# A change to a kernel

A Trainium2 kernel in raw Bass. Each change is traced through the code before it is run; then its result is given, and at the end why.

## The inputs

From the reference program:

~~~python
kernel_name = 'mk_prb_d2_jaxref_r8_64ac61'
~~~

The reference program's inputs, by name, type and shape:

~~~text
L0_attn_hidden_states: float32 [4, 256, 256]
L0_attn_q_a_w: float32 [192, 256]
L0_attn_q_a_ln_w: float32 [192]
L0_attn_q_b_w: float32 [3072, 192]
L0_attn_kv_a_w: float32 [128, 256]
L0_attn_kv_a_ln_w: float32 [64]
L0_attn_kv_b_w: float32 [4096, 64]
L0_attn_o_w: float32 [256, 2048]
L0_ffn_router_w: float32 [256, 8]
L0_ffn_w1: float32 [8, 256, 1024]
L0_ffn_w2: float32 [8, 512, 256]
L0_ffn_w_gate: float32 [256, 1024]
L0_ffn_w_up: float32 [256, 1024]
L0_ffn_w_down: float32 [1024, 256]
L1_attn_Wq: float32 [256, 256]
L1_attn_Wk: float32 [256, 256]
L1_attn_Wv: float32 [256, 256]
L1_attn_Wo: float32 [256, 256]
L1_ffn_w_gate_up: float32 [2048, 256]
L1_ffn_w_proj: float32 [256, 1024]
~~~

## The kernel

This version passes the check below. Parts that the changes do not touch are left out, as marked.

~~~python
from contextlib import ExitStack
import numpy as np
import concourse.bass as bass
from concourse import mybir
ALU = mybir.AluOpType
ACT = mybir.ActivationFunctionType
AX = mybir.AxisListType
F32 = mybir.dt.float32
F32R = mybir.dt.float32r
BF16 = mybir.dt.bfloat16
P = 128
B, S, D = 4, 256, 256
T = B * S
NT = T // P
KD = D // P
CH = 512
NC = T // CH
H0, NOPE, ROPE, VD, QL, CKV = 16, 128, 64, 128, 192, 64
PAIRS = H0 // 2
SCALE0 = (NOPE + ROPE) ** -0.5
E, INTER, SHARED = 8, 512, 1024
ES = SHARED // INTER
TILES = 2 * T // P + E - 1
JI = INTER // P
H1, DH1 = 16, 16
# ... lines 26 to 33 left out
K_PE, K_NOPE, K_KB, K_VB, K_OW, K_END = 0, 512, 1024, 1152, 1408, 1920
# ... lines 35 to 63 left out
class Layers:
    def __init__(self, nc, ctx, dram):
        self.nc, self.ctx, self.dram, self.spent = nc, ctx, dram, []
    def sb(self, name, shape, dt=F32, ctx=None):
        return (ctx or self.ctx).enter_context(self.nc.sbuf_tensor(name, shape, dt))
    def within(self, name, shape, dt, words, start=None):
        return self.nc.alloc_sbuf_tensor_at(name, shape, dt, offset=(start or self.large) + 4 * words)
    def ps(self, name, shape, dt=F32, ctx=None):
        return (ctx or self.ctx).enter_context(self.nc.psum_tensor(name, shape, dt))
    def sem(self, name, ctx=None):
        sem = self.nc.alloc_semaphore(name)
        if ctx:
            ctx.callback(self.spent.append, sem)
        return sem
# ... lines 78 to 81 left out
class Norm:
    def __init__(self, L, tag, ctx, xn, tp, landed=None):
        self.L, self.xn, self.tp, self.landed = L, xn, tp, landed
# ... lines 85 to 89 left out
        self.mv_ready, self.std_ready, self.xn_ready, self.turned, self.hi_ready, self.lo_ready = (
            L.sem(f"{name}_{tag}", ctx) for name in (
                "mv_ready", "std_ready", "xn_ready", "turned", "xt_hi_ready", "xt_lo_ready"))
    def vector(self, dve):
        nc, XR, half = self.L.nc, self.L.XR, NT // NC
        nc.vector.memset(self.eps[:], LN_EPS).then_inc(self.mv_ready, 1)
        for c in range(NC):
# ... lines 97 to 100 left out
            for t in range(c * half, (c + 1) * half):
                dve.wait_ge(self.mv_ready, c * half + t + 2)
# ... lines 103 to 111 left out
        for g in range(NC * KD):
            dve.wait_ge(self.hi_ready, g + 1)
            k, c = g % KD, g // KD
            nc.vector.tensor_sub(self.L.XTl[:, k, c * CH:(c + 1) * CH], self.tp[g][:],
                                 self.L.XTh[:, k, c * CH:(c + 1) * CH]).then_inc(self.lo_ready, 1)
    def scalar(self, act):
        nc, half = self.L.nc, NT // NC
        for c in range(NC):
            ts = slice(c * half, (c + 1) * half)
            act.wait_ge(self.mv_ready, 1 + 2 * half * (c + 1))
            nc.scalar.activation(self.std[:, ts], self.mv[:, ts, 1], ACT.Sqrt, bias=self.eps[:]).then_inc(
                self.std_ready, 1)
        for g in range(NC * KD):
            k, c = g % KD, g // KD
            act.wait_ge(self.turned, g + 1)
            nc.scalar.copy(self.L.XTh[:, k, c * CH:(c + 1) * CH], self.tp[g][:]).then_inc(self.hi_ready, 1)
# ... lines 128 to 137 left out
    nc.tensor.matmul(out, wh, xh, start=start, stop=False, skip_group_check=True)
    nc.tensor.matmul(out, wh, xl, start=False, stop=False, skip_group_check=True)
    return nc.tensor.matmul(out, wl, xh, start=False, stop=stop, skip_group_check=True)
def first_projection(L):
    nc = L.nc
    CN = L.consts
    with ExitStack() as ctx:
# ... lines 145 to 157 left out
        ks = L.sb("ks", [P, NT, ROPE], ctx=ctx)
# ... lines 159 to 171 left out
        chosen, counted = L.sem("chosen", ctx), L.sem("counted", ctx)
        with nc.Block() as block:
            @block.sync
            def _(sp):
                for c in range(NC):
                    ts = slice(c * NT // NC, (c + 1) * NT // NC)
                    sp.dma_start(L.XR[:, ts, :], L.dram["x"].rearrange("(t p) d -> p t d", p=P)[:, ts, :]).then_inc(
                        norm.landed[c], 16)
                sp.dma_start(L.consts[:], L.dram["consts"]).then_inc(L.consts_landed, 16)
                sp.dma_start(wa[:], L.dram["wa"].rearrange("(k p) n -> p k n", p=P)).then_inc(wa_landed, 16)
                sp.dma_start(lnw[:], L.dram["lnw"].partition_broadcast(P)).then_inc(fn_landed, 16)
                sp.dma_start(FN[:], L.dram["first_consts"]).then_inc(fn_landed, 16)
                sp.dma_start(L.pk[:], L.dram["pairs"][0]).then_inc(L.pk_landed, 16)
                sp.dma_start(R.consts[:], L.dram["route_consts"]).then_inc(R.landed, 16)
                sp.wait_ge(cleared, 1)
                sp.dma_start(L.xs.rearrange("(p n) d -> p n d", n=TILES),
                             zero[:].unsqueeze(1).broadcast_to([P, TILES, D])).then_inc(L.xs_clear, 16)
                sp.wait_ge(L.xs_clear, 16)
            @block.tensor
            def _(pe):
# ... lines 192 to 220 left out
            def _(act):
                norm.scalar(act)
                act.wait_ge(wa_landed, 16)
                nc.scalar.copy(wah[:], wa[:]).then_inc(wa_hi, 1)
                for t in range(NT):
                    act.wait_ge(projected, t + 1)
                    nc.scalar.copy(A[:, t, :], pa[t % 4][:, 0:NA]).then_inc(copied, 1)
                    if t:
                        act.wait_ge(squared, t)
                    nc.scalar.activation(sq[:, 0:QL], pa[t % 4][:, 0:QL], ACT.Square,
                                         accum_out=ssq[:, 0, t:t + 1]).then_inc(q_squared, 1)
                    act.wait_ge(q_squared, t + 1)
                    nc.scalar.activation(sq[:, 0:CKV], pa[t % 4][:, QL:QL + CKV], ACT.Square,
                                         accum_out=ssq[:, 1, t:t + 1]).then_inc(squared, 1)
                    if t % 4 == 3:
                        ts = slice(t - 3, t + 1)
                        act.wait_ge(squared, t + 1)
                        act.wait_ge(chain, 1)
                        nc.scalar.activation(rms[:, 0, ts], ssq[:, 0, ts], ACT.Sqrt, scale=1.0 / QL, bias=eps[:])
                        nc.scalar.activation(rms[:, 1, ts], ssq[:, 1, ts], ACT.Sqrt, scale=1.0 / CKV,
                                             bias=eps[:]).then_inc(rms_ready, 1)
                dst = [L.q0h, L.q1s, L.keh, L.koh]
                for g in range(8):
                    c, j = g // 4, g % 4
                    act.wait_ge(turned, g + 1)
                    nc.scalar.copy(dst[j][:, c * CH:(c + 1) * CH], tp[j][:]).then_inc(hi_ready, 1)
            @block.vector
            def _(dve):
# ... lines 249 to 291 left out
                def latents_lo(g):
# ... lines 293 to 297 left out
                    else:
                        dst = (L.q0h, L.q0l) if j == 0 else (L.keh, L.kel) if j == 2 else (L.koh, L.kol)
                        nc.vector.tensor_sub(dst[1][:, cs], tp[j][:], dst[0][:, cs]).then_inc(lo_ready, 1)
# ... lines 301 to 316 left out
            def _(pool):
                def tab(c0, a, b):
                    v = FN[:, c0:c0 + 128].rearrange("p (s d) -> p s d", s=2)[:, :, a:b]
                    return v.unsqueeze(1).broadcast_to([P, B // NC, 2, b - a])
                def tiles(ap):
                    return ap.rearrange("p (b s) d -> p b s d", s=2)
                pe0, hf = QL + CKV, ROPE // 2
                pool.wait_ge(fn_landed, 32)
                for c in range(NC):
                    ts = slice(4 * c, 4 * c + 4)
                    pool.wait_ge(copied, 4 * c + 4)
                    nc.gpsimd.tensor_mul(tiles(kc[:, ts]), tiles(A[:, ts, pe0:pe0 + ROPE]),
                                         tab(F_COST, 0, ROPE)).then_inc(turned_pe, 1)
                    nc.gpsimd.tensor_mul(tiles(ks[:, ts, 0:hf]), tiles(A[:, ts, pe0 + hf:pe0 + ROPE]),
                                         tab(F_SINT, 0, hf)).then_inc(turned_pe, 1)
                    nc.gpsimd.tensor_mul(tiles(ks[:, ts, hf:ROPE]), tiles(A[:, ts, pe0:pe0 + hf]),
                                         tab(F_SINT, hf, ROPE)).then_inc(turned_pe, 1)
                    pool.wait_ge(turned_pe, 5 * c + 3)
                    nc.gpsimd.tensor_add(TT[:, ts, 320:384], kc[:, ts], ks[:, ts]).then_inc(turned_pe, 1)
                    nc.gpsimd.tensor_add(TT[:, ts, 384:448], kc[:, ts], ks[:, ts]).then_inc(turned_pe, 1)
class Routing:
    PARTS = 10
    def __init__(self, L, ctx):
        self.L = L
# ... lines 341 to 345 left out
        self.before = L.sb("before", [P, NT, E], ctx=ctx)
# ... lines 347 to 353 left out
    def part(self, dve, i):
        L, v = self.L, self.L.nc.vector
        r0, r1, r2, r3, rv, before, total = (self.r0[:], self.r1[:], self.r2[:], self.r3[:], self.rv, self.before,
                                             self.total)
# ... lines 358 to 397 left out
def latent_attention(L):
    nc = L.nc
    CN = L.consts
    with ExitStack() as ctx:
# ... lines 402 to 406 left out
        wvh = [L.sb(f"wvh{i}", [P, 2, D], F32R, ctx=ctx) for i in range(3)]
        wvl = [L.sb(f"wvl{i}", [P, 2, D], F32R, ctx=ctx) for i in range(3)]
# ... lines 409 to 425 left out
        x_ps = [L.ps(f"x_ps{i}", [P, CH], ctx=ctx) for i in range(2)]
        sem = lambda name: L.sem(name, ctx)
        aux_done, scaled = sem("aux_done"), sem("scaled")
        w_hi, w_lo, pe_hi, pe_lo = sem("w_hi"), sem("w_lo"), sem("pe_hi"), sem("pe_lo")
# ... lines 430 to 433 left out
        U = PAIRS * B * 2
# ... lines 435 to 442 left out
        def wait(eng, s, v):
            if v > 0:
                eng.wait_ge(s, v)
        with nc.Block() as block:
            @block.sync
            def _(sp):
                for p in range(PAIRS):
                    wait(sp, w_lo, 2 * p)
                    wait(sp, pe_lo, p)
                    if p:
                        sp.dma_start(pk[:], L.dram["pairs"][p]).then_inc(pk_landed, 16)
                    if p < E - SPARE:
                        sp.dma_start(L.raw1[:, p], L.dram["w1"][p].rearrange("(k p) n -> p k n", p=P)).then_inc(
                            L.raw_landed, 16)
                sp.wait_ge(q_lo, 4 * PAIRS)
                for e in range(E - SPARE, E):
                    sp.dma_start(L.raw1[:, e], L.dram["w1"][e].rearrange("(k p) n -> p k n", p=P)).then_inc(
                        L.raw_landed, 16)
            @block.tensor
            def _(pe):
                def aux(n):
                    p, i = n // AUX, n % AUX
                    out = x_ps[n % 2]
                    if n >= 2 and i in (2, 3):
                        pe.wait_ge(w_lo, 2 * p + i - 1)
# ... lines 468 to 483 left out
                    else:
                        c, j = piece(i)
                        if i == 2:
                            pe.wait_ge(w_lo, 2 * p + 1)
                            pe.wait_ge(pe_lo, p + 1)
                        x, m = slice(c * CH, (c + 1) * CH), slice(j * P, (j + 1) * P)
                        wh, wl = wqh[p % 2], wql[p % 2]
# ... lines 491 to 526 left out
                def output(u):
                    p, b, h = u // 8, u % 8 // 2, u % 2
                    pe.wait_ge(cx_lo, u + 1)
                    if b == 0 and h == 0:
                        pe.wait_ge(w_lo, 2 * p + 2)
# ... lines 532 to 550 left out
            def _(dve):
# ... lines 552 to 561 left out
                def invert(u):
                    dve.wait_ge(exped, u + 1)
                    wait(dve, normed, u - 1)
                    nc.vector.reciprocal(rs[u % 2][:], sums[u % 2][:]).then_inc(inverted, 1)
# ... lines 566 to 579 left out
                def aux_scale(n):
# ... lines 581 to 585 left out
                    src = x_ps[n % 2][:].rearrange("p (b s) -> p b s", b=2)
                    tab = CN[:, (C_COSE, C_COSO, C_SINQ)[j]:][:, 0:S].unsqueeze(1).broadcast_to([P, 2, S])
                    if j == 2:
                        b = 2 * p + c
                        wait(dve, q_added, 2 * b - 2)
                        nc.vector.tensor_mul(bt[b % 2][:].rearrange("p (b s) -> p b s", b=2), src, tab).then_inc(scaled, 1)
                    else:
                        a = 4 * p + 2 * c + j
                        wait(dve, q_lo, a - 1)
                        nc.vector.tensor_mul(qt[a % 2][:].rearrange("p (b s) -> p b s", b=2), src, tab).then_inc(scaled, 1)
                def aux_fold_lo(n):
# ... lines 597 to 599 left out
                    dve.wait_ge(w_hi, 2 * p + i + 1)
                    if i == 0:
                        src = x_ps[n % 2][:, 0:4 * CKV].rearrange("p (k h c) -> p k h c", k=2, h=2)
                        hi = wqh[p % 2][:, :, 0:4 * CKV].rearrange("p k (j c) -> p k j c", c=CKV)[:, :, 0:4:3, :]
                        lo = wql[p % 2][:, :, 0:4 * CKV].rearrange("p k (j c) -> p k j c", c=CKV)[:, :, 0:4:3, :]
                        nc.vector.tensor_sub(lo, src, hi).then_inc(w_lo, 1)
                    else:
                        src = x_ps[n % 2][:].rearrange("p (h d) -> p h d", h=2)
                        wait(dve, out_done, 8 * (p - 2))
                        nc.vector.tensor_sub(wvl[p % 3][:], src, wvh[p % 3][:]).then_inc(w_lo, 1)
# ... lines 610 to 626 left out
            def _(act):
# ... lines 628 to 644 left out
                def probs_hi(u):
                    act.wait_ge(turned, u + 1)
                    wait(act, mixed, u - 1)
                    nc.scalar.copy(pth[u % 2][:], t_ps[u % 2][:, 0:3 * P]).then_inc(pt_hi, 1)
                def context_hi(u):
                    act.wait_ge(mixed, u + 1)
                    wait(act, out_done, u - 1)
                    nc.scalar.copy(cxh[u % 2][:], c_ps[:, u % 2, :]).then_inc(cx_hi, 1)
                def rotary_hi(p):
                    act.wait_ge(pk_landed, 16 * (p + 1))
                    wait(act, scaled, 6 * (p - 1))
                    hi = wqh[p % 2][:, :, CKV:3 * CKV]
                    src = pk[:, K_PE:K_PE + 512].rearrange("p (k c) -> p k c", k=2)
                    nc.scalar.copy(hi, src[:, :, 0:P])
                    nc.scalar.copy(wqh[p % 2][:, :, 2 * P:3 * P], src[:, :, P:2 * P]).then_inc(pe_hi, 1)
                def fold_hi(n):
                    p, i = n // AUX, n % AUX
                    if i == 0:
                        act.wait_ge(aux_done, n + 1)
                        wait(act, scaled, 6 * (p - 1))
                        src = x_ps[n % 2][:, 0:4 * CKV].rearrange("p (k h c) -> p k h c", k=2, h=2)
                        hi = wqh[p % 2][:, :, 0:4 * CKV].rearrange("p k (j c) -> p k j c", c=CKV)[:, :, 0:4:3, :]
                        nc.scalar.copy(hi, src).then_inc(w_hi, 1)
                    elif i == 1:
                        act.wait_ge(aux_done, n + 1)
                        wait(act, out_done, 8 * (p - 2))
                        src = x_ps[n % 2][:].rearrange("p (h d) -> p h d", h=2)
                        nc.scalar.copy(wvh[p % 3][:], src).then_inc(w_hi, 1)
                def queries_hi(n):
                    p, i = n // AUX, n % AUX
                    if i >= 2 and piece(i)[1] != 2:
# ... lines 676 to 679 left out
                        nc.scalar.copy(qh[p % 2][:, j, c * CH:(c + 1) * CH], qt[a % 2][:]).then_inc(q_hi, 1)
# ... lines 681 to 697 left out
            def _(pool):
                for p in range(PAIRS):
                    pool.wait_ge(pe_hi, p + 1)
                    wait(pool, scaled, 6 * (p - 1))
                    src = pk[:, K_PE:K_PE + 512].rearrange("p (k c) -> p k c", k=2)
# ... lines 703 to 705 left out
                    for a in range(4 * p, 4 * p + 4):
# ... lines 707 to 716 left out
                        nc.gpsimd.tensor_sub(ql[p % 2][:, j, c * CH:(c + 1) * CH], qt[a % 2][:],
                                             qh[p % 2][:, j, c * CH:(c + 1) * CH]).then_inc(q_lo, 1)
# ... lines 719 to 726 left out
class Ternary:
    W = 512
# ... lines 729 to 732 left out
    def __init__(self, L, ctx):
        self.L, self.nc = L, L.nc
        W, NG = self.W, self.NG
# ... lines 736 to 780 left out
    def load(self, sp, n):
        L = self.L
        if n >= 2:
            sp.wait_ge(self.signed, n - 1)
        dst = self.wf[n % 2][:]
        if n < self.RG // 2:
            dst = dst.rearrange("p (r d) -> p r d", r=2)
            src = L.dram["w_gate_up"][2 * n * P:(2 * n + 2) * P, :].rearrange("(r p) d -> p r d", p=P)
        else:
            r, h = (n - self.RG // 2) // 2, (n - self.RG // 2) % 2
            src = L.dram["w_proj"][r * P:(r + 1) * P, h * self.W:(h + 1) * self.W]
        sp.dma_start(dst, src).then_inc(self.landed[n % 2], 16)
# ... lines 793 to 849 left out
    def place(self, act, n):
        nc, L = self.nc, self.L
        act.wait_ge(self.turned, n + 1)
        src = self.tp[n % 2]
        if n < self.RG // 2:
            dst = L.wg[:, :, 2 * n * P:(2 * n + 2) * P].rearrange("p k (r c) -> p r k c", r=2)
            src = src.rearrange("p (r k c) -> p r k c", r=2, k=KD)
# ... lines 857 to 862 left out
def routed_experts(L, tern):
    nc = L.nc
    IDENT = L.consts[:, C_ID:C_ID + P]
    with ExitStack() as ctx:
# ... lines 867 to 883 left out
        sem = lambda name: L.sem(name, ctx)
# ... lines 885 to 891 left out
        def wait(eng, s, v):
            if v > 0:
                eng.wait_ge(s, v)
# ... lines 895 to 900 left out
        with nc.Block() as block:
            @block.sync
            def _(sp):
                def shared(e):
                    for dst, src in ((L.shared1, "w1"), (L.shared2, "w2")):
                        sp.dma_start(dst[e][:], L.dram[src][E + e].rearrange("(k p) n -> p k n", p=P)).then_inc(
                            L.shared_landed[e], 16)
                sp.wait_ge(L.scattered, 16 * 2 * NT)
                for i in range(-2, TILES + 3):
                    if i + 2 < TILES:
                        wait(sp, x_turned, i + 1)
                        sp.dma_start(xg[i % 2][:], L.xs[(i + 2) * P:(i + 3) * P, :]).then_inc(x_landed[i % 2], 16)
                    if 0 <= i < TILES:
                        wait(sp, w2_lo, i - 1)
                        w2 = L.dram["w2"][bass.ds(expert(sp, i), 1)].rearrange("e (k p) n -> p (e k) n", p=P)
                        sp.dma_start(raw2[i % 2][:], w2).then_inc(w2_landed[i % 2], 16)
                    if i == TILES:
                        sp.wait_ge(w1_lo, 2 * TILES)
                        shared(0)
                    if i >= 3:
                        sp.wait_ge(y_ready, i - 2)
                        sp.dma_start(L.ys[(i - 3) * P:(i - 2) * P, :], y[:]).then_inc(L.y_stored, 16)
                    if 0 <= i < TILES:
                        for n in tern.loads(i):
                            tern.load(sp, n)
                for e in range(1, ES):
                    shared(e)
            @block.tensor
            def _(pe):
# ... lines 930 to 973 left out
            def _(act):
                act.wait_ge(L.raw_landed, 16 * E)
                def split_w1(i, h, e):
                    wait(act, (g_done, u_done)[h], i - 1)
                    m = slice(h * INTER, (h + 1) * INTER)
                    nc.scalar.copy(w1h[i % 2][:, :, m].unsqueeze(1), L.raw1[:, bass.ds(e, 1), :, m]).then_inc(w1_hi, 1)
                def split_w2(i):
                    act.wait_ge(w2_landed[i % 2], 16 * (i // 2 + 1))
                    wait(act, down_done, i - 1)
                    nc.scalar.copy(w2h[i % 2][:], raw2[i % 2][:]).then_inc(w2_hi, 1)
                def turned_x(i):
                    act.wait_ge(x_turned, i + 1)
                    wait(act, u_done, i - 1)
                    nc.scalar.copy(xgh[i % 2][:], tx_ps[:]).then_inc(x_hi, 1)
# ... lines 988 to 991 left out
                def turned_a(i):
                    act.wait_ge(a_turned, i + 1)
                    wait(act, down_done, i - 1)
                    nc.scalar.copy(ath[i % 2][:], ta_ps[:]).then_inc(a_hi, 1)
# ... lines 996 to 1014 left out
            def _(dve):
# ... lines 1016 to 1052 left out
            def _(pool):
                for i in range(TILES):
                    pool.wait_ge(w2_hi, i + 1)
                    nc.gpsimd.tensor_sub(w2l[i % 2][:], raw2[i % 2][:], w2h[i % 2][:]).then_inc(w2_lo, 1)
                    for k in tern.plan[i]["pool"]:
                        tern.pool_step(pool, k)
def shared_expert(L, tern):
    nc = L.nc
    with ExitStack() as ctx:
        w1, w2 = L.shared1, L.shared2
        w1h, w1l = ([L.sb(f"{name}{e}", [P, KD, 2 * INTER], F32R, ctx=ctx) for e in range(ES)] for name in ("w1h", "w1l"))
        w2h, w2l = ([L.sb(f"{name}{e}", [P, JI, D], F32R, ctx=ctx) for e in range(ES)] for name in ("w2h", "w2l"))
        sg = [L.sb(f"sg{i}", [P, CH], ctx=ctx) for i in range(2)]
        af = [L.sb(f"af{i}", [P, CH], ctx=ctx) for i in range(3)]
        ah, al = (L.within(name, [P, JI, T], F32R, i * JI * T) for i, name in enumerate(("ah", "al")))
        g_ps = [L.ps(f"g_ps{i}", [P, CH], ctx=ctx) for i in range(2)]
        u_ps = [L.ps(f"u_ps{i}", [P, CH], ctx=ctx) for i in range(2)]
        d_ps = [L.ps(f"d_ps{i}", [P, D], ctx=ctx) for i in range(2)]
        sem = lambda name: L.sem(name, ctx)
# ... lines 1072 to 1078 left out
        PC = JI * NC
        def wait(eng, s, v):
            if v > 0:
                eng.wait_ge(s, v)
# ... lines 1083 to 1088 stand in the diff
            @block.tensor
            def _(pe):
                for e in range(ES):
                    if e:
                        pe.wait_ge(w1_lo, 2 * KD * (e + 1))
                    for c in range(NC):
                        for j in range(JI):
                            n = e * PC + c * JI + j
                            x = slice(c * CH, (c + 1) * CH)
                            for ps, free, col in ((g_ps, silued, j), (u_ps, gated, JI + j)):
                                if n == 0:
                                    pe.wait_ge(w1_lo, KD * (1 + (col == JI)))
                                wait(pe, free, n - 1)
                                m = slice(col * P, (col + 1) * P)
# ... lines 1103 to 1109 left out
                    for t in range(NT):
                        n = e * NT + t
                        pe.wait_ge(a_lo, e * PC + JI * (t // 4 + 1))
                        wait(pe, summed, n - 1)
                        x = slice(t * P, (t + 1) * P)
                        for j in range(JI):
                            mm = three(nc, d_ps[n % 2][:], ah[:, j, x], al[:, j, x], w2h[e][:, j, :], w2l[e][:, j, :],
                                       j == 0, j == JI - 1)
# ... lines 1118 to 1122 left out
            def _(act):
                def split_w1(e):
                    act.wait_ge(L.shared_landed[e], 32)
                    for h in range(2):
                        for k in range(KD):
                            m = slice(h * INTER, (h + 1) * INTER)
                            nc.scalar.copy(w1h[e][:, k, m], w1[e][:, k, m]).then_inc(w1_hi, 1)
                def split_w2(e):
                    nc.scalar.copy(w2h[e][:], w2[e][:]).then_inc(w2_hi, 1)
                split_w1(0)
                for e in range(ES):
                    for i in range(PC + 1):
# ... lines 1135 to 1139 left out
                        if i:
# ... lines 1141 to 1143 left out
                            nc.scalar.copy(ah[:, j, c * CH:(c + 1) * CH], af[m % 3][:]).then_inc(a_hi, 1)
# ... lines 1145 to 1160 left out
            def _(dve):
# ... lines 1162 to 1167 left out
                def lo(m):
# ... lines 1169 to 1182 left out
                for e in range(ES):
                    for i in range(PC):
# ... lines 1185 to 1189 left out
                        if i:
                            lo(n - 1)
# ... lines 1192 to 1194 left out
                        if i == PC - 3 and e + 1 < ES:
# ... lines 1196 to 1200 left out
                    lo(e * PC + PC - 1)
                    if e == ES - 1:
                        for q in range(ES * PC - 3, ES * PC):
                            combine(q)
                        dve.wait_ge(combined, ES * PC)
                    for t in range(NT):
# ... lines 1207 to 1209 left out
                        dve.wait_ge(combined, PC * (e + 1) - 3 if e < ES - 1 else ES * PC)
# ... lines 1211 to 1215 left out
            def _(pool):
                def gather(q):
                    wait(pool, combined, q - 3)
                    t = q % NT
                    nc.gpsimd.indirect_dma_start(
                        gy[q % 4][:], None, L.ys,
                        bass.IndirectOffsetOnAxis(ap=L.rows[:, q // NT, t:t + 1], axis=0)).then_inc(gathered[q % 4], 16)
                pool.wait_ge(L.y_stored, 16 * TILES)
                for q in range(4):
                    gather(q)
                for n in range(ES * PC):
                    if 3 <= n and n + 1 < ES * PC:
                        gather(n + 1)
                    for k in tern.plan[TILES + n]["pool"]:
                        tern.pool_step(pool, k)
                for slot in tern.plan[TILES + SHARED_SLOTS:]:
                    for k in slot["pool"]:
                        tern.pool_step(pool, k)
# ... lines 1234 to 1246 stand in the diff
            if v > 0:
                eng.wait_ge(s, v)
# ... lines 1249 to 1272 stand in the diff
                    for k in range(KD):
                        mm = three(nc, x_ps[n % 2][:], wh[:, what, k, m * P:(m + 1) * P],
                                   wl[:, what, k, m * P:(m + 1) * P], L.XTh[:, k, c * CH:(c + 1) * CH],
                                   L.XTl[:, k, c * CH:(c + 1) * CH], k == 0, k == KD - 1)
# ... lines 1277 to 1298 stand in the diff
    with ExitStack() as ctx:
        tril = L.sb("tril", [P, 2 * S], ctx=ctx)
        wo = L.sb("wo", [P, 4, D], ctx=ctx)
        woh = L.sb("woh", [P, 4, D], F32R, ctx=ctx)
# ... lines 1303 to 1307 left out
        pth, ptl = ([L.within(f"{name}{i}", [P, 2, S], F32R, (2 * i + j) * 2 * S, L.ternary) for i in range(3)]
                    for j, name in enumerate(("pth1_", "ptl1_")))
        cxh, cxl = ([L.within(f"{name}{i}", [P, S], F32R, (2 * 3 + i) * 2 * S + j * S, L.ternary) for i in range(4)]
                    for j, name in enumerate(("cxh1_", "cxl1_")))
# ... lines 1312 to 1318 left out
        x_ps = [L.ps(f"o1_ps{i}", [P, CH], ctx=ctx) for i in range(2)]
        sem = lambda name: L.sem(name, ctx)
        stored = sem("stored")
        w_landed, w_hi, w_lo = sem("wo1_landed"), sem("wo1_hi"), sem("wo1_lo")
# ... lines 1323 to 1328 left out
        def wait(eng, s, v):
            if v > 0:
                eng.wait_ge(s, v)
        qs, ks = L.qs, L.ks
        U = B * H1
        def window(b, k, part):
            return vz[b % 2][:, k].rearrange("p g (j c) -> p g j c", c=P + 32)[:, :, :, part * DH1:(part + 1) * DH1]
        def by_head(b, k):
            return x_ps[b % 2][:, k * D:(k + 1) * D].rearrange("p (g j c) -> p g j c", j=4, c=DH1)
        with nc.Block() as block:
            @block.sync
            def _(sp):
                sp.dma_start(wo[:], L.dram["wo_st"].rearrange("(k p) n -> p k n", p=P)).then_inc(w_landed, 16)
                sp.dma_start(tril[:], L.dram["tril"]).then_inc(w_landed, 16)
                out = L.dram["out"].rearrange("(b r p) d -> p b r d", b=B, p=P)
                for b in range(B):
                    sp.wait_ge(added, b + 1)
                    sp.dma_start(out[:, b], L.XR[:, 2 * b:2 * b + 2, :]).then_inc(stored, 16)
                sp.wait_ge(stored, 16 * B)
            @block.tensor
            def _(pe):
                pe.wait_ge(L.stacked, 16 * 12)
                def values(b):
                    wait(pe, added, b - 1)
                    for r in range(2):
# ... lines 1354 to 1360 stand in the diff
                    r0, g = 64 * (h // 8), h % 8
                    wait(pe, masked, u - 1)
                    for r in range(2):
                        q = slice(b * S + r * P, b * S + (r + 1) * P)
                        mm = nc.tensor.matmul(s_ps[u % 2][:, r, :], qs[r0:r0 + 48, g, q],
                                              ks[r0:r0 + 48, g, b * S:(b + 1) * S], start=True, stop=True,
# ... lines 1367 to 1376 left out
                def context(u):
# ... lines 1378 to 1383 left out
                    for k in range(2):
                        v = vz[b % 2][:, k, h // 4, h % 4 * P:(h % 4 + 1) * P]
                        for i, part in enumerate((pth, ptl)):
                            mm = nc.tensor.matmul(c_ps[g % 2][:], v, part[u % 3][:, k, :],
# ... lines 1388 to 1390 left out
                def output(b):
                    pe.wait_ge(cx_lo, 4 * b + 4)
                    o = x_ps[b % 2]
                    if b == 0:
                        pe.wait_ge(w_lo, 1)
# ... lines 1396 to 1401 left out
                for step in range(U + 12):
                    if 0 <= step < U:
# ... lines 1404 to 1413 left out
            def _(act):
# ... lines 1415 to 1430 left out
                def probs_hi(u):
                    act.wait_ge(turned, u + 1)
                    wait(act, mixed, u - 2)
                    nc.scalar.copy(pth[u % 3][:], t_ps[u % 2][:]).then_inc(pt_hi, 1)
                def context_hi(g):
                    act.wait_ge(mixed, 4 * g + 4)
                    wait(act, out_done, g // 4)
                    nc.scalar.copy(cxh[g % 4][:], c_ps[g % 2][:]).then_inc(cx_hi, 1)
                for step in range(U + 12):
                    if 0 <= step - 6 < U:
                        probs_hi(step - 6)
                    if 0 <= step - 2 < U:
                        exp(step - 2)
                    if 0 <= step - 8 < U and (step - 8) % 4 == 3:
                        context_hi((step - 8) // 4)
                    if step == 6:
                        act.wait_ge(w_landed, 32)
                        nc.scalar.copy(woh[:], wo[:]).then_inc(w_hi, 1)
# ... lines 1449 to 1451 left out
            def _(dve):
# ... lines 1453 to 1464 left out
                def invert(u):
                    dve.wait_ge(exped, u + 1)
                    nc.vector.reciprocal(rs[u % 4][:], sums[u % 4][:]).then_inc(inverted, 1)
# ... lines 1468 to 1474 left out
                def add_out(b):
                    dve.wait_ge(out_done, b + 1)
                    x = L.XR[:, 2 * b:2 * b + 2, :]
                    nc.vector.tensor_add(x, x_ps[b % 2][:].rearrange("p (r d) -> p r d", r=2), x).then_inc(added, 1)
# ... lines 1479 to 1481 left out
                        ins = nc.vector.tensor_sub(window(b, k, 1), by_head(b, k), window(b, k, 0))
                    ins.then_inc(vz_ready, 1)
                dve.wait_ge(w_landed, 32)
                values_lo(0)
# ... lines 1486 to 1493 stand in the diff
                        probs_lo(step - 6)
                    if 0 <= step - 8 < U and (step - 8) % 4 == 3:
                        context_lo((step - 8) // 4)
                    if step - 10 > 0 and (step - 10) % H1 == 0:
                        add_out((step - 10) // H1 - 1)
                    if step == 7:
                        dve.wait_ge(w_hi, 1)
                        nc.vector.tensor_sub(wol[:], wo[:], woh[:]).then_inc(w_lo, 1)
# ... lines 1502 to 1504 left out
            def _(pool):
                for i in range(2):
                    nc.gpsimd.memset(vz[i][:].bitcast(F32), 0.0).then_inc(vz_zero, 1)
                for u in range(U):
                    pool.wait_ge(inverted, u + 1)
                    wait(pool, turned, u - 2)
                    nc.gpsimd.tensor_mul(pn[u % 3][:], ex[u % 4][:],
                                         rs[u % 4][:].unsqueeze(2).broadcast_to([P, 2, S])).then_inc(normed, 1)
def ternary_ffn(L):
# ... lines 1514 to 1522 stand in the diff
        ones = L.sb("ones", [P, 2], ctx=ctx)
        eps = L.sb("eps1", [P, 1], ctx=ctx)
        rms = L.sb("rms1", [P, NT], ctx=ctx)
        inv = L.sb("inv1", [P, NT], ctx=ctx)
        g_ps = [L.ps(f"gf_ps{i}", [P, CH], ctx=ctx) for i in range(2)]
        u_ps = [L.ps(f"uf_ps{i}", [P, CH], ctx=ctx) for i in range(2)]
        n_ps = L.ps("n_ps", [P, NT, 2], ctx=ctx)
        d_ps = [L.ps(f"df_ps{i}", [P, D], ctx=ctx) for i in range(2)]
        sem = lambda name: L.sem(name, ctx)
        g_done, u_done, silued, gated, h_hi, h_lo = (sem("gf_done"), sem("uf_done"), sem("siluedf"), sem("gatedf"),
                                                     sem("h_hi"), sem("h_lo"))
# ... lines 1534 to 1536 left out
        NPC = JH * NC
        def wait(eng, s, v):
            if v > 0:
                eng.wait_ge(s, v)
        def two(out, w, xh, xl, start, stop):
# ... lines 1542 to 1547 stand in the diff
                    c, j = n // JH, n % JH
                    x = slice(c * CH, (c + 1) * CH)
                    for ps, free, done, col in ((g_ps, silued, g_done, j), (u_ps, gated, u_done, JH + j)):
                        wait(pe, free, n - 1)
                        for k in range(KD):
# ... lines 1553 to 1562 left out
                for t in range(NT):
                    wait(pe, summed, t - 1)
                    x = slice(t * P, (t + 1) * P)
                    for j in range(JH):
                        nc.tensor.matmul(d_ps[t % 2][:], hh[:, j, x], L.wp[:, j, :], start=(j == 0), stop=False,
                                         skip_group_check=True)
                        mm = nc.tensor.matmul(d_ps[t % 2][:], hl[:, j, x], L.wp[:, j, :], start=False,
                                              stop=(j == JH - 1), skip_group_check=True)
                    mm.then_inc(down_done, 1)
            @block.scalar
            def _(act):
                for n in range(NPC + 1):
                    if n < NPC:
# ... lines 1576 to 1581 stand in the diff
                        nc.scalar.copy(hh[:, j, c * CH:(c + 1) * CH], hf[m % 3][:]).then_inc(h_hi, 1)
                        wait(act, accd, m - 1)
                        nc.scalar.activation(sq[m % 2][:], hf[m % 3][:], ACT.Square).then_inc(squared, 1)
                act.wait_ge(norms, 1)
                nc.scalar.activation(rms[:], n_ps[:, :, 0], ACT.Sqrt, scale=1.0 / HF, bias=eps[:]).then_inc(rooted, 1)
            @block.vector
            def _(dve):
                nc.vector.memset(ones[:], 1.0)
                nc.vector.memset(eps[:], RMS_EPS1).then_inc(inverted, 1)
                def lo(n):
                    c, j = n // JH, n % JH
                    x = slice(c * CH, (c + 1) * CH)
                    dve.wait_ge(h_hi, n + 1)
                    nc.vector.tensor_sub(hl[:, j, x], hf[n % 3][:], hh[:, j, x]).then_inc(h_lo, 1)
                for n in range(NPC):
                    dve.wait_ge(silued, n + 1)
                    dve.wait_ge(u_done, n + 1)
                    wait(dve, h_lo, n - 2)
                    wait(dve, squared, n - 2)
                    nc.vector.tensor_mul(hf[n % 3][:], u_ps[n % 2][:], sg[n % 2][:]).then_inc(gated, 1)
                    if n:
                        lo(n - 1)
                lo(NPC - 1)
                dve.wait_ge(rooted, 1)
                nc.vector.reciprocal(inv[:], rms[:]).then_inc(inverted, 1)
                dve.wait_ge(inverted, 2)
                for t in range(NT):
                    dve.wait_ge(down_done, t + 1)
                    nc.vector.scalar_tensor_tensor(out=L.XR[:, t, :], in0=d_ps[t % 2][:], scalar=inv[:, t:t + 1],
                                                   in1=L.XR[:, t, :], op0=ALU.mult, op1=ALU.add).then_inc(summed, 1)
            @block.gpsimd
            def _(pool):
                for n in range(NPC):
                    c, j = n // JH, n % JH
                    x = slice(c * CH, (c + 1) * CH)
                    pool.wait_ge(squared, n + 1)
                    wait(pool, accd, n)
                    if j == 0:
                        ins = nc.gpsimd.tensor_copy(acc[:, x], sq[n % 2][:])
# ... lines 1621 to 1642 stand in the diff
        L.consts = L.sb("consts", [P, C_END])
        L.XR = L.sb("XR", [P, NT, D])
        L.XTh = L.sb("XTh", [P, KD, T], F32R)
        L.XTl = L.sb("XTl", [P, KD, T], F32R)
        L.pick = L.sb("pick", [P, 2, NT])
        L.rows = L.sb("rows", [P, 2, NT], mybir.dt.int32)
        L.te = L.sb("te", [1, TILES], mybir.dt.int32)
        L.xs = nc.dram_tensor("expert_rows", (TILES * P, D), F32).ap()
        L.ys = nc.dram_tensor("expert_results", (TILES * P, D), F32).ap()
        L.heads = nc.dram_tensor("heads", (2, 2, H1 * DH1, T), F32).ap()
        L.xs_clear, L.scattered, L.raw_landed = L.sem("xs_clear"), L.sem("scattered"), L.sem("raw_landed")
        L.y_stored = L.sem("y_stored")
        L.consts_landed = L.sem("consts_landed")
        L.raw1 = L.sb("raw1", [P, E, KD, 2 * INTER])
        L.large = nc.sbuf_base - 4 * E * KD * 2 * INTER
# ... lines 1658 to 1663 stand in the diff
            L.xn = L.sb("xn", [P, NT, D], ctx=attention)
            L.routing = Routing(L, attention)
            L.pk, L.pk_landed = L.sb("pk", [P, K_END], ctx=attention), L.sem("pk_landed", attention)
            L.q0h, L.q0l, L.q1s, L.keh, L.kel, L.koh, L.kol = (
                L.sb(name, [P, T], F32R, ctx=attention)
                for name in ("q0h", "q0l", "q1s", "keh", "kel", "koh", "kol"))
            L.c2 = L.sb("c2", [P, NT, 2 * CKV], F32R, ctx=attention)
# ... lines 1671 to 1673 left out
        with ExitStack() as second:
            L.wg = L.sb("wg", [P, KD, 2 * HF], F32R, ctx=second)
            L.wp = L.sb("wp", [P, HF // P, D], F32R, ctx=second)
            L.ternary = nc.sbuf_base - 4 * (KD * 2 * HF + HF // P * D)
            with ExitStack() as ternary:
# ... lines 1679 to 1689 stand in the diff
    lat = np.r_[0:QL, P:QL]
    swap = np.r_[ROPE // 2:ROPE, 0:ROPE // 2]
    qb = q_b_w.reshape(H0, NOPE + ROPE, QL)
    kv = kv_b_w.reshape(H0, NOPE + VD, CKV)
    out = np.empty((PAIRS, P, K_END), np.float32)
    for p in range(PAIRS):
        e, o = 2 * p, 2 * p + 1
        pe = np.concatenate([qb[e, NOPE:], qb[o, NOPE:], qb[o, NOPE:][swap], qb[e, NOPE:][swap]], 0)
        out[p, :, K_PE:K_NOPE] = pe[:, lat].T.reshape(2, P, 4 * ROPE).transpose(1, 0, 2).reshape(P, 8 * ROPE)
        for i, h in enumerate((e, o)):
# ... lines 1700 to 1702 left out
            out[p, :, K_OW + i * D:K_OW + (i + 1) * D] = o_w[:, h * VD:(h + 1) * VD].T
    return out
def kernel(**inputs):
# ... lines 1706 to 1708 left out
    half = INTER
    consts, first_consts, route_consts, tril = constants()
    wg, wu, wd = a["L0_ffn_w_gate"], a["L0_ffn_w_up"], a["L0_ffn_w_down"]
    shared1 = np.stack([np.concatenate([wg[:, i:i + half], wu[:, i:i + half]], 1) for i in (0, half)])
    shared2 = np.stack([wd[0:half], wd[half:]])
    wo = a["L1_attn_Wo"].reshape(H1, DH1, D)
    arrays = {
        "x": a["L0_attn_hidden_states"].reshape(T, D),
# ... lines 1717 to 1720 left out
        "wa": np.concatenate([a["L0_attn_q_a_w"].T, a["L0_attn_kv_a_w"].T, a["L0_ffn_router_w"]], 1),
# ... lines 1722 to 1725 left out
        "w_qkv": np.stack([a["L1_attn_Wq"], a["L1_attn_Wk"], a["L1_attn_Wv"]]),
# ... lines 1727 to 1732 left out
    dram = {k: nc.dram_tensor(f"in_{k}", v.shape, mybir.dt.from_np(v.dtype), kind="ExternalInput").ap()
            for k, v in arrays.items()}
    dram["out"] = nc.dram_tensor("out", (T, D), F32, kind="ExternalOutput").ap()
# ... lines 1736 to 1738 left out
~~~

## The check

Each version is built for the chip and then run in the instruction-level simulator with its race detector on. The run must end, and the outputs must be finite and agree with the reference within bounds. A version can fail by a data race, a semaphore race, a deadlock, NaN or inf, wrong values, a read of memory that it has not written, or a refusal by the build. The simulator fills memory that was never written with NaN and refuses most reads of bytes that still belong to an earlier tile.

## Change 1, to the kernel above

~~~diff
--- before.py
+++ after.py
@@ -1083,6 +1083,8 @@
         with nc.Block() as block:
             @block.sync
             def _(sp):
+                sp.dma_start(L.w_qkv[:], L.dram["w_qkv"].rearrange("j (k p) n -> p j k n", p=P)).then_inc(
+                    L.qkv_landed, 16)
                 for i in range(TILES, len(tern.plan) + 3):
                     for n in tern.loads(i):
                         tern.load(sp, n)
@@ -1234,13 +1236,10 @@
 def second_projection(L):
     nc = L.nc
     with ExitStack() as ctx:
-        w = L.sb("w_qkv", [P, 3, KD, D], ctx=ctx)
-        wh, wl = (L.sb(name, [P, 2, KD, D], F32R, ctx=ctx) for name in ("wqk_h", "wqk_l"))
-        fh, fl = ([L.sb(f"{name}{i}", [P, CH], F32R, ctx=ctx) for i in range(2)] for name in ("fh", "fl"))
+        wh, wl, bounced = L.wqkh, L.wqkl, L.bounced
+        fh, fl = ([L.sb(f"{name}{i}", [P, CH], F32R, ctx=ctx) for i in range(4)] for name in ("fh", "fl"))
         x_ps = [L.ps(f"x1_ps{i}", [P, CH], ctx=ctx) for i in range(2)]
         sem = lambda name: L.sem(name, ctx)
-        w_landed, w_hi, w_lo = sem("wq1_landed"), sem("wq1_hi"), sem("wq1_lo")
-        bounced = [sem("bounced0"), sem("bounced1")]
         pdone, f_hi, f_lo = sem("pdone"), sem("f_hi"), sem("f_lo")
         PIECES = 2 * KD * NC
         def wait(eng, s, v):
@@ -1249,24 +1248,14 @@
         with nc.Block() as block:
             @block.sync
             def _(sp):
-                sp.dma_start(w[:], L.dram["w_qkv"].rearrange("j (k p) n -> p j k n", p=P)).then_inc(w_landed, 16)
                 for n in range(PIECES):
                     what, m, c = n // 4, n % 4 // 2, n % 2
                     sp.wait_ge(f_lo, n + 1)
                     for i, src in enumerate((fh, fl)):
                         sp.dma_start(L.heads[what, i, m * P:(m + 1) * P, c * CH:(c + 1) * CH],
-                                     src[n % 2][:].bitcast(F32)).then_inc(bounced[n % 2], 16)
-                for what in range(2):
-                    for i in range(2):
-                        sp.wait_ge(bounced[i], 16 * 2 * 2 * (what + 1))
-                    for i, part in enumerate(((0, 1, 0), (0, 0, 1))[what]):
-                        for half in range(2):
-                            src = L.heads[what, part].rearrange("(s g d) t -> s d g t", s=2, d=DH1)[half]
-                            dst = (L.qs, L.ks)[what][64 * half + DH1 * i:64 * half + DH1 * (i + 1), :, :]
-                            sp.dma_start(dst.bitcast(F32), src).then_inc(L.stacked, 16)
+                                     src[n % 4][:].bitcast(F32)).then_inc(bounced[n % 4], 16)
             @block.tensor
             def _(pe):
-                pe.wait_ge(w_lo, 1)
                 for n in range(PIECES):
                     what, m, c = n // 4, n % 4 // 2, n % 2
                     wait(pe, f_lo, n - 1)
@@ -1277,22 +1266,15 @@
                     mm.then_inc(pdone, 1)
             @block.scalar
             def _(act):
-                act.wait_ge(w_landed, 16)
-                nc.scalar.copy(wh[:], w[:, 0:2]).then_inc(w_hi, 1)
-                nc.scalar.copy(L.wvh[:], w[:, 2]).then_inc(w_hi, 1)
                 for n in range(PIECES):
                     act.wait_ge(pdone, n + 1)
-                    wait(act, bounced[n % 2], 16 * 2 * (n // 2))
-                    nc.scalar.copy(fh[n % 2][:], x_ps[n % 2][:]).then_inc(f_hi, 1)
+                    wait(act, bounced[n % 4], 16 * 2 * (n // 4))
+                    nc.scalar.copy(fh[n % 4][:], x_ps[n % 2][:]).then_inc(f_hi, 1)
             @block.vector
             def _(dve):
-                dve.wait_ge(w_hi, 1)
-                nc.vector.tensor_sub(wl[:], w[:, 0:2], wh[:]).then_inc(w_lo, 1)
-                dve.wait_ge(w_hi, 2)
-                nc.vector.tensor_sub(L.wvl[:], w[:, 2], L.wvh[:])
                 for n in range(PIECES):
                     dve.wait_ge(f_hi, n + 1)
-                    nc.vector.tensor_sub(fl[n % 2][:], x_ps[n % 2][:], fh[n % 2][:]).then_inc(f_lo, 1)
+                    nc.vector.tensor_sub(fl[n % 4][:], x_ps[n % 2][:], fh[n % 4][:]).then_inc(f_lo, 1)
 def second_attention(L):
     nc = L.nc
     CN = L.consts
@@ -1354,7 +1336,7 @@
                         x = slice((2 * b + r) * P, (2 * b + r + 1) * P)
                         for k in range(KD):
                             mm = three(nc, x_ps[b % 2][:, r * D:(r + 1) * D], L.XTh[:, k, x], L.XTl[:, k, x],
-                                       L.wvh[:, k, :], L.wvl[:, k, :], k == 0, k == KD - 1)
+                                       L.wvh[:, 0, k, :], L.wvl[:, 0, k, :], k == 0, k == KD - 1)
                     mm.then_inc(v_done, 1)
                 def scores(u):
                     b, h = u // H1, u % H1
@@ -1486,8 +1468,8 @@
                 for step in range(U + 12):
                     if 0 <= step - 1 < U:
                         mask(step - 1)
-                    if 0 <= step - 2 < U:
-                        invert(step - 2)
+                    if 0 <= step - 3 < U:
+                        invert(step - 3)
                     if 0 <= step - 1 < U:
                         negate(step - 1)
                     if 0 <= step - 6 < U:
@@ -1514,9 +1496,9 @@
     nc = L.nc
     JH = HF // P
     with ExitStack() as ctx:
+        hh = L.sb("hh", [P, JH, T], F32R, ctx=ctx)
         sg = [L.sb(f"sg1_{i}", [P, CH], ctx=ctx) for i in range(2)]
         hf = [L.sb(f"hf{i}", [P, CH], ctx=ctx) for i in range(3)]
-        hh = L.sb("hh", [P, JH, T], F32R, ctx=ctx)
         hl = L.sb("hl", [P, JH, T], F32R, ctx=ctx)
         sq = [L.sb(f"sqf{i}", [P, CH], ctx=ctx) for i in range(2)]
         acc = L.sb("acc_sq", [P, T], ctx=ctx)
@@ -1542,6 +1524,16 @@
             nc.tensor.matmul(out, w, xh, start=start, stop=False, skip_group_check=True)
             return nc.tensor.matmul(out, w, xl, start=False, stop=stop, skip_group_check=True)
         with nc.Block() as block:
+            @block.sync
+            def _(sp):
+                for what in range(2):
+                    for bounced in L.bounced:
+                        sp.wait_ge(bounced, 16 * 2 * (what + 1))
+                    for i, part in enumerate(((0, 1, 0), (0, 0, 1))[what]):
+                        for half in range(2):
+                            src = L.heads[what, part].rearrange("(s g d) t -> s d g t", s=2, d=DH1)[half]
+                            dst = (L.qs, L.ks)[what][64 * half + DH1 * i:64 * half + DH1 * (i + 1), :, :]
+                            sp.dma_start(dst.bitcast(F32), src).then_inc(L.stacked, 16)
             @block.tensor
             def _(pe):
                 for n in range(NPC):
@@ -1576,6 +1568,9 @@
                         act.wait_ge(g_done, n + 1)
                         wait(act, gated, n - 1)
                         nc.scalar.activation(sg[n % 2][:], g_ps[n % 2][:], ACT.Silu).then_inc(silued, 1)
+                    if n == 1:
+                        for bounced in L.bounced:
+                            act.wait_ge(bounced, 16 * 2 * 2)
                     if n:
                         m, c, j = n - 1, (n - 1) // JH, (n - 1) % JH
                         act.wait_ge(gated, m + 1)
@@ -1621,22 +1616,32 @@
                     else:
                         ins = nc.gpsimd.tensor_add(acc[:, x], acc[:, x], sq[n % 2][:])
                     ins.then_inc(accd, 1)
-def old_norm(L):
+def second_norm(L):
     nc = L.nc
     with ExitStack() as ctx:
         xn = L.sb("xn_1", [P, NT, D], ctx=ctx)
         tp = [L.ps(f"tpn{i}", [P, CH], ctx=ctx) for i in range(4)]
         norm = Norm(L, "1", ctx, xn, tp)
+        w_hi = L.sem("wq1_hi", ctx)
+        parts = ((L.wqkh, L.wqkl, slice(0, 2)), (L.wvh, L.wvl, slice(2, 3)))
         with nc.Block() as block:
             @block.vector
             def _(dve):
                 norm.vector(dve)
             @block.scalar
             def _(act):
+                act.wait_ge(L.qkv_landed, 16)
+                for hi, _lo, j in parts:
+                    nc.scalar.copy(hi[:], L.w_qkv[:, j]).then_inc(w_hi, 1)
                 norm.scalar(act)
             @block.tensor
             def _(pe):
                 norm.tensor(pe)
+            @block.gpsimd
+            def _(pool):
+                for i, (hi, lo, j) in enumerate(parts):
+                    pool.wait_ge(w_hi, i + 1)
+                    nc.gpsimd.tensor_sub(lo[:], L.w_qkv[:, j], hi[:])
 def build(nc, dram):
     with ExitStack() as ctx:
         L = Layers(nc, ctx, dram)
@@ -1658,6 +1663,8 @@
         L.shared1 = [L.within(f"shared1{e}", [P, KD, 2 * INTER], F32, 2 * JI * T + e * KD * 2 * INTER) for e in range(ES)]
         L.shared2 = [L.within(f"shared2{e}", [P, JI, D], F32, 2 * JI * T + ES * KD * 2 * INTER + e * JI * D)
                      for e in range(ES)]
+        L.w_qkv = L.within("w_qkv", [P, 3, KD, D], F32, 2 * JI * T + ES * (KD * 2 * INTER + JI * D))
+        L.qkv_landed = L.sem("qkv_landed")
         L.shared_landed = [L.sem(f"shared_landed{e}") for e in range(ES)]
         L.qs, L.ks = (L.within(name, [P, H1 // 2, T], F32R, i * (H1 // 2) * T) for i, name in enumerate(("qs", "ks1")))
         with ExitStack() as attention:
@@ -1679,11 +1686,14 @@
                 tern = Ternary(L, ternary)
                 routed_experts(L, tern)
                 shared_expert(L, tern)
-            old_norm(L)
             with ExitStack() as attention:
                 L.stacked = L.sem("stacked", attention)
-                L.wvh, L.wvl = (L.sb(name, [P, KD, D], F32R, ctx=attention) for name in ("wv_h", "wv_l"))
-                second_projection(L)
+                L.bounced = [L.sem(f"bounced{i}", attention) for i in range(4)]
+                L.wvh, L.wvl = (L.sb(name, [P, 1, KD, D], F32R, ctx=attention) for name in ("wv_h", "wv_l"))
+                with ExitStack() as projection:
+                    L.wqkh, L.wqkl = (L.sb(name, [P, 2, KD, D], F32R, ctx=projection) for name in ("wqk_h", "wqk_l"))
+                    second_norm(L)
+                    second_projection(L)
                 ternary_ffn(L)
                 second_attention(L)
 def pack_pairs(q_b_w, kv_b_w, o_w):
~~~

### Trace

1. The diff in order.
- shared_expert sync: a leading DMA fills `L.w_qkv`, incrementing `L.qkv_landed` by 16.
- second_projection: local `w`, its splits and their waits go. `wh, wl` become `L.wqkh, L.wqkl`, `fh`/`fl` grow from 2 to 4 slots, `bounced` from 2 to 4 semaphores, and the twelve stacking DMAs leave.
- second_attention: `L.wvh`/`L.wvl` gain an index 0, and `invert(step - 2)` becomes `invert(step - 3)`.
- ternary_ffn: `hh` is allocated first, a sync program receives the stacking DMAs, and ACT waits for `bounced` at `n == 1`.
- old_norm becomes second_norm, with ACT copies and Pool subtractions of the weights.
- build: `L.w_qkv`, `L.qkv_landed`, `L.bounced` and a nested `projection` context.

2. Where does `L.w_qkv` lie? In words from `L.large`: `ah`/`al` hold 0..8192, as 2*JI*T = 2*4*1024. `shared1` takes 2*2048, to 12288, and `shared2` takes 2*1024, to 14336. `w_qkv` takes 3*2*256 = 1536, to 15872. `raw1` has 8*2*1024 = 16384 words, so the view fits and overlays only expert 7 of `raw1`. Its readers are in routed_experts, whose Block ends before shared_expert's opens. No printed shared_expert view reaches 14336.

3. Who overwrites `w_qkv` later? `ks` starts at word 8192 and has 8*1024 words, so its g = 6 and 7 rows cover 14336..15872. The writes are now the stacking DMAs of ternary_ffn. The reads of `w_qkv` are `nc.scalar.copy(hi[:], L.w_qkv[:, j])` and the Pool subtraction, both in the second_norm Block, two Blocks earlier. They are separated.

4. Is the weight split ordered? ACT runs `act.wait_ge(L.qkv_landed, 16)`; one DMA gives exactly 16. The copies bring `w_hi` to 1 and 2, and Pool waits for 1, then 2, before each subtraction. The Pool instructions have disjoint outputs, and neither reads what the other wrote. Shapes: `L.w_qkv[:, 0:2]` is [P,2,2,256], matching `wqkh`. `L.w_qkv[:, 2:3]` is [P,1,2,256], matching `wvh`. The operands are in SBUF, which Pool may access, and the kernel already has Pool write F32R in `w2l`.

5. Removed waits. `pe.wait_ge(w_lo, 1)` covered `wl`, and the DVE waits on `w_hi` covered the splits. All those writes now lie in the preceding Block. `wqkh`/`wqkl` live in `projection`, which encloses both second_norm and second_projection, so they are not reused between writing and reading. `wvh`/`wvl` live in `attention`, so they last until `values` reads index 0.

6. The four-slot ring. Pieces n = 0..3: ACT's threshold is 32*(n//4) = 0, so it does not wait. At n = 4 ACT needs `bounced[0]` >= 32, which is both DMAs of piece 0 (`fh` and `fl`). Then `fh[0]` is written; DVE passes `f_hi` >= 5 and writes `fl[0]`, also after that wait. At n = 7 the same holds with `bounced[3]`. The PSUM slots stay at two: PE at n waits `f_lo` >= n-1, meaning piece n-2 was read by DVE, and by ACT before it. That closes `x_ps`.

7. Can a wait on `bounced` be met by mixed increments? DMAs of piece 4 are issued only after `f_lo` >= 5, hence after ACT saw 32 on that semaphore. So 32 means piece 0 in full and 64 means pieces 0 and 4. The Trainium skill's DMA page warns that two DMAs in flight on one semaphore may fill each other's count. Here both DMAs of a piece are always waited for together, at the full sum, so no partial inference is made.

8. Stacking. For `what = 0` the sync engine waits 32 on all four semaphores, which covers pieces 0..3, exactly `n // 4 == 0`. For `what = 1` it waits 64, covering pieces 4..7. Each `what` issues 3*2 = 6 DMAs, 12 in all, matching `pe.wait_ge(L.stacked, 16 * 12)`. `L.heads` is thus read after it was landed. The destinations `qs`/`ks` overlay `ah`, `al`, `shared1` and `shared2`, whose readers ended in shared_expert.

9. second_projection no longer waits for its last bounce DMAs, so `fh`/`fl` are freed while still being read. Who takes those bytes? From the base left by `wvl`: `wqkh`+`wqkl` are 2*4096 = 8192 bytes, then `fh`/`fl` are 8*2048 = 16384 bytes, ending at 24576. In ternary_ffn `hh` comes first with JH*T*4 bytes. HF follows from `w_proj` being loaded in halves h = 0, 1 of W = 512, so HF = 1024, JH = 8 and `hh` is 32768 bytes. It covers the whole freed range, so `sg`, `hf`, `hl` and the rest begin beyond it. This rests on allocation in order from one base, as `L.large = nc.sbuf_base - ...` suggests.

10. Is the first write of `hh` ordered with those DMAs? The only writer is the ACT copy inside `if n:`, first at n = 1. Just before it, `if n == 1:` waits for 64 on each of four semaphores, the final totals of 2 pieces * 2 DMAs * 16. At n = 0 ACT writes only `sg[0]`, beyond 32768. This does not deadlock: the DMAs were issued in the previous Block. `L.bounced` belongs to `attention`, so it is not spent before these waits.

11. second_norm's own `xn_1` and statistics use bytes that second_projection later reuses for `fh`/`fl`. All users there are engine instructions of an ended Block. `tp` takes four PSUM banks and is freed likewise. Whether the Norm lines left out touch anything else is not visible.

12. The delayed `invert`: does any wait cycle arise? At DVE step s the order is `mask(s-1)`, `invert(s-3)`, `negate(s-1)`, `probs_lo(s-6)`. `probs_lo(s-6)` needs ACT's `probs_hi(s-6)`, which needs the transpose of unit s-6, which needs `normed` and so `invert(s-6)`, issued at step s-3. ACT's `exp(s-2)` with four `ex` slots would need Pool to have finished unit s-6, again inverted at step s-3. PE's scores need `masked` u-1 only. The last, `invert(U-1)`, falls at step U+2 < U+12. No cycle appears.

13. Did the earlier `invert` also guard a buffer? Its `exped` wait ordered later DVE writes behind ACT reads. For `negate(s-1)`, the preceding `invert(s-3)` still proves `exp(s-3)` finished, enough for two slots. For `mask(s-1)`, the preceding invert is now that of unit s-4, so `exp(s-4)` is proved, enough for three slots but not two unless `mask` waits itself. The depth of that buffer and `mask`'s waits are left out, so no fault can be set down. `sums` and `rs` have four slots, whose reuse passes through `exp`; its waits are also left out.

14. Weighing. The riskiest new access is the ACT write to `hh` over bytes still read by bounce DMAs. `act.wait_ge(bounced, 16 * 2 * 2)` closes it, and putting `hh` first keeps the other tiles away. The `ks` overlay on `w_qkv` is closed by the Block order. The remaining doubt is the unseen guard on `mask`, which would show as a data race. The printed lines point to a pass.

Verdict before the run: it passes the check (chance of passing: 77 in 100).

### Result

The version passed the check.

## Why change 1 passed

A near version failed with a data race:

~~~text
RaceCondition: Single-core race (core 0)
WRITE(hh) without proper synchronization with prior op READ(fh1) that updates bounced1 to 48, but this WRITE only waited on bounced1 >= 32 since its last clear or decrement (64 increments before that are not counted). The prior op is SDMA packets on HWDGE queue of SP (qSPDynamicHW) engines 0,1,2,3,4,5,6,7,8,9,10,11,12,13,14,15 (#120 on engine 0).
Prior Instruction I-9714 :  SP DMACopy wait:S[f_lo]>=6 out=[dt.float32@heads_set+524800:[[1024, 128], [1, 512]]] in=[dt.float32@fh1_set:[[512, 128], [1, 512]]] queue=qSPDynamicHW mode=Copy oob_is_err=True cce_op=AluOpType.bypass single_packet=False ant_dge_precooked=True  update:S[bounced1]+=16
[cut]
~~~

From that version to this one:

~~~diff
--- before.py
+++ after.py
@@ -1497,7 +1497,7 @@
     JH = HF // P
     with ExitStack() as ctx:
+        hh = L.sb("hh", [P, JH, T], F32R, ctx=ctx)
         sg = [L.sb(f"sg1_{i}", [P, CH], ctx=ctx) for i in range(2)]
         hf = [L.sb(f"hf{i}", [P, CH], ctx=ctx) for i in range(3)]
-        hh = L.sb("hh", [P, JH, T], F32R, ctx=ctx)
         hl = L.sb("hl", [P, JH, T], F32R, ctx=ctx)
         sq = [L.sb(f"sqf{i}", [P, CH], ctx=ctx) for i in range(2)]
@@ -1569,4 +1569,7 @@
                         wait(act, gated, n - 1)
                         nc.scalar.activation(sg[n % 2][:], g_ps[n % 2][:], ACT.Silu).then_inc(silued, 1)
+                    if n == 1:
+                        for bounced in L.bounced:
+                            act.wait_ge(bounced, 16 * 2 * 2)
                     if n:
                         m, c, j = n - 1, (n - 1) // JH, (n - 1) % JH
~~~

`second_projection` no longer waits for its last bounce DMAs before its context frees `fh` and `fl`. The waits on `bounced` moved into `ternary_ffn`'s sync program, which orders no ACT write. The new tiles take the same bytes.

The near version shows the break. Its message names the read of `fh1` behind `wait:S[f_lo]>=6`, destination offset 524800. That is piece n = 5 (what = 1, m = 0, c = 1), the `fh` DMA that lifts `bounced1` from 32 to 48. ACT had only waited for 32, from `wait(act, bounced[n % 4], 16 * 2 * (n // 4))` at n = 5. With `sg` (4096 bytes) and `hf` (6144) first, `hh` began 10240 bytes in. `fh1` begins there too: 8192 for `wqk_h`/`wqk_l`, plus 2048 for `fh0`.

Here `act.wait_ge(bounced, 16 * 2 * 2)` demands 64, the full total of two pieces with two DMAs each, on all four semaphores before ACT first writes `hh`. `hh` stands first, so it alone covers the freed 24576 bytes, given JH = 8. The deciding rule comes from the message: an engine's overwrite must be ordered behind the completion of the DMA that reads the bytes, and a wait for a lower count of that DMA's semaphore does not by itself give this. The Trainium skill's DMA page agrees that only the full increment shows completion.

On a chip. No chip run of this version is shown, and a pass in the simulator leaves that open.

The trace in hindsight. The forecast was right. Steps 9 and 10 decided it: the freed range ends at 24576, `hh` takes 32768, and 64 is awaited on each semaphore before the first copy into `hh`. The near message confirms the layout, since `hh` then met `fh1`. Step 9 inferred HF = 1024 from the loader, and its stacked allocation order from `L.large`. Step 13 left the guard on `mask` open because those lines are left out; the pass settles in the simulator that the later `invert` exposed no race there. The same holds for step 11's left-out Norm lines. Moving `hh` without the wait, or adding the wait without the move, was not run.

To carry over. When a block stops waiting for its outgoing DMAs before its buffers are freed, lay out the next allocations in bytes. Check that the engine first writing the overlapped bytes is ordered behind the completion of all those DMAs, as by a wait for the final total of every semaphore they raise, not for a ring-reuse threshold.
